# A change to a kernel

A Trainium2 kernel in raw Bass for eight cores. Each change is traced through the code before it is run; then its result is given, and at the end why.

## The inputs

From the reference program:

~~~python
kernel_name = 'mk_adj_resnorm_d2_adj_256_ad6de9'
~~~

The reference program's inputs, by name, type and shape, before any split over the cores:

~~~text
x: float32 [16, 1024, 256]
adj: float32 [16, 1024, 1024]
L0_gnn_W1: float32 [5, 256, 512]
L0_gnn_b1: float32 [5, 512]
L0_gnn_W2: float32 [5, 512, 256]
L0_gnn_b2: float32 [5, 256]
L0_gnn_fusion_w: float32 [5]
L1_gnn_w_se: float32 [3, 256]
L1_gnn_b_se: float32 [3]
L1_gnn_conv1_w: float32 [256, 256, 1]
L1_gnn_bn1_g: float32 [256]
L1_gnn_bn1_b: float32 [256]
L1_gnn_bn1_m: float32 [256]
L1_gnn_bn1_v: float32 [256]
L1_gnn_conv2_w: float32 [256, 256, 17]
L1_gnn_bn2_g: float32 [256]
L1_gnn_bn2_b: float32 [256]
L1_gnn_bn2_m: float32 [256]
L1_gnn_bn2_v: float32 [256]
L1_gnn_w_msg: float32 [256, 256]
L1_gnn_b_msg: float32 [256]
L1_gnn_w_ih: float32 [768, 512]
L1_gnn_b_ih: float32 [768]
L1_gnn_w_hh: float32 [768, 256]
L1_gnn_b_hh: float32 [768]
~~~

## The kernel

This version passes the check below. Parts that the changes do not touch are left out, as marked.

~~~python
from contextlib import ExitStack
import numpy as np
import concourse.bass as bass
from concourse import mybir
P = 128
NCORES = 8
NB, N, D = 16, 1024, 256
B = NB // NCORES
DC = D // P
NT = N // P
H2 = N // 2
DH = 512
HC = DH // P
GROUPS = [list(range(25)), [0, 1, 2, 3, 4, 5, 6, 7, 8], [0, 9, 10, 11, 12, 13, 14],
          [6, 7, 8, 12, 13, 14], [3, 4, 5, 9, 10, 11]]
NG = len(GROUPS)
GN = 25
GP = 32
# ... lines 19 to 24 stand in the diff
W3 = 3 * D
# ... lines 26 to 31 left out
AX = mybir.AxisListType.X
# ... lines 33 to 37 left out
    def sem(self, name):
        return self.ctx.enter_context(self.nc.semaphore(f"{self.tag}_{name}"))
class Region:
    def __init__(self, nc, start, size):
        self.nc, self.end, self.limit = nc, start, start + size
    def sb(self, name, shape, dt=F32):
        at = self.end
        self.end += -(-4 * int(np.prod(shape[1:])) // 32) * 32
        assert self.end <= self.limit, (name, self.end - self.limit)
        return self.nc.alloc_sbuf_tensor_at(name, shape, dt, offset=at)
class Shared:
    pass
def products(nc, out, pairs, start=True, stop=True):
    last = None
    steps = [(a, b) for ah, al, bh, bl in pairs for a, b in ((ah, bh), (ah, bl), (al, bh))]
    for k, (a, b) in enumerate(steps):
        last = nc.tensor.matmul(out, a, b, start=start and k == 0, stop=stop and k == len(steps) - 1)
    return last
def whole_program(nc, t):
    with ExitStack() as ctx:
        m = Space(nc, ctx, "f")
        TAP_BYTES = 4 * DC * NPAIR * D
        STREAM_BYTES = 4 * 2 * DC * 2 * PQ
        SLOTS = 3
        at = [-(-nc.sbuf_base // 32) * 32]
        def region(size):
            at[0] += size
            return Region(nc, at[0] - size, size)
        f = Shared()
        x_place = region(2 * 4 * B * DC * N)
# ... lines 68 to 80 stand in the diff
        wlo = taps_place.sb("wlo", [P, 2, DC * 3, D], F32R)
        f.h = region(4 * 2 * DC * 4 * HQ)
        h4 = Region(nc, f.h.end, 4 * 2 * DC * 4 * HQ).sb("h4", [P, 2 * DC, 4, HQ])
# ... lines 84 to 92 left out
        sums_place = Region(nc, f.sums.end, 2 * 4 * DC * 2 * H2)
        M0 = sums_place.sb("M0", [P, DC, 2, H2])
        Y0 = sums_place.sb("Y0", [P, DC, 2, H2])
# ... lines 96 to 121 stand in the diff
        w1lo = w1_place.sb("w1lo", [P, DC, D], F32R)
# ... lines 123 to 127 left out
        ident = f.spare.sb("ident", [P, P])
        bn = f.spare.sb("bn", [P, 2, 4, DC])
        bnp = f.spare.sb("bnp", [P, 2, DC])
        scale = f.spare.sb("scale", [P, 2, DC])
        shift = f.spare.sb("shift", [P, 2, DC])
        minus_scale = f.spare.sb("minus_scale", [P, DC])
        half = f.half = f.spare.sb("half", [P, B * NT])
# ... lines 135 to 164 stand in the diff
        bag = m.sem("mean_var_done")
        fadd = m.sem("fused_added")
# ... lines 167 to 170 left out
        xhr = m.sem("x1T_hi_ready")
        xlr = m.sem("x1T_lo_ready")
        cw = m.sem("conv1_weights_split")
        c1 = m.sem("conv1_multiplied")
        hr = m.sem("h_ready")
# ... lines 176 to 199 left out
        START = {j: [(0, 0), (1, 1), (0, 3)] for j in (0, 1, 2)} | {3: [(1, 0), (0, 2), (1, 3)]}
        LAST_USE = [max(n for n, sm in enumerate(SUMS) if sm[2] == k) for k in range(ND)]
        OPS = [(n, odd, co) for n, sm in enumerate(SUMS) if n > 1 for odd in ADDS[sm[1]] for co in range(DC)]
# ... lines 203 to 209 stand in the diff
                 ((0, 1), range(0, 1), 16)]
        NU = len(UNITS)
        X1_STORES = 16 * sum(len(u[0]) for u in UNITS)
        def span(e):
            bs, ks, _n = UNITS[e]
            return slice(bs[0], bs[-1] + 1), slice(ks[0] * P, (ks[-1] + 1) * P)
        def part_of(bank, e):
# ... lines 217 to 236 stand in the diff
        f.taps_split, f.multiplied, f.streams, f.y_added, f.y_summed, f.Y_SUMS = wo, c2, dr, ya, sr, OPS_TO[NS - 1]
        nodes_sync, nodes_gpsimd, nodes_scalar, nodes_vector, nodes_tensor = nodes_stage(nc, t, m, f)
        with nc.Block() as block:
# ... lines 240 to 264 stand in the diff
                    sp.wait_ge(x1r, ready)
                    for b in bs:
                        at = slice(ks[0], ks[-1] + 1)
                        sp.dma_start(t["x1"][b][:, at, :], x1[:, b, at, :]).then_inc(x_st, 16)
                sp.wait_ge(x_st, X1_STORES)
                nodes_late()
            @block.gpsimd
# ... lines 272 to 278 stand in the diff
                def rstd_of(ph):
                    bs, ks = PHASES[ph]
                    at = (slice(None), slice(bs[0], bs[-1] + 1), slice(ks[0], ks[-1] + 1))
                    pool.wait_ge(vep, 2 * ph + 2)
                    h = half[:, 0:len(bs) * len(ks)].rearrange("p (b k) -> p b k", b=len(bs))
                    nc.gpsimd.tensor_tensor(rstd[at], veps[at], h, ALU.pow).then_inc(rst, 1)
                    pool.wait_ge(rst, 2 * ph + 1)
                    nc.gpsimd.tensor_tensor(offset[at], negmean[at], rstd[at], ALU.mult).then_inc(rst, 1)
                def sum_taps(a):
                    c = PS[a]
                    pool.wait_ge(wo, 4 * a + 1)
                    pool.dma_start(taps(c, 0), taps(c, 1), accum_op=ALU.add).then_inc(ts, 16)
                    pool.wait_ge(ts, 32 * a - 16)
                    pool.dma_start(taps(c, 0), taps(c, 2), accum_op=ALU.add).then_inc(ts, 16)
                nodes_early, nodes_late = nodes_gpsimd(pool)
                pool.wait_ge(dve, 5)
                nc.gpsimd.tensor_tensor(dpow[:, :], dsafe[:, :], ghalf[:, :], ALU.pow).then_inc(pw, 1)
                rstd_of(0)
# ... lines 297 to 303 stand in the diff
                    for b in range(B):
                        pool.wait_ge(yb, B * co + b + 1)
                        pool.dma_start(y[:, co, b, :], xlo[:, b, co, :].bitcast(F32), accum_op=ALU.add).then_inc(yi, 16)
# ... lines 307 to 310 left out
            def _(act):
# ... lines 312 to 325 left out
                def scale_x(ph):
                    act.wait_ge(rst, 2 * ph + 2)
                    for b, k in PHASE_TILES[ph]:
                        nc.scalar.activation(x1[:, b, k, :], x1[:, b, k, :], ACT.Identity, scale=rstd[:, b, k:k + 1],
                                             bias=offset[:, b, k:k + 1]).then_inc(x1r, 1)
                def high_x(e):
# ... lines 332 to 338 stand in the diff
                    for c in range(DC):
# ... lines 340 to 353 stand in the diff
                        ins = nc.scalar.activation(hT[:, k, e, :], bank[:, e * GR:(e + 1) * GR], ACT.Relu,
# ... lines 355 to 368 stand in the diff
                        if k == 0 and i == 0:
# ... lines 370 to 381 left out
                def begin_y(co, b):
                    if co == b == 0:
                        act.wait_ge(wo, 4)
                    nc.scalar.activation(y[:, co, b, :], xhi[:, b, co, :].bitcast(F32), ACT.Identity,
                                         bias=shift[:, 1, co:co + 1]).then_inc(yb, 1)
                (nodes_early, bias_s, hi_rows, exps, hi_msg, hi_A, weights_high, first_gate_weights,
# ... lines 388 to 421 stand in the diff
                for k in range(1, SLOTS):
# ... lines 423 to 453 left out
            def _(v):
# ... lines 455 to 457 left out
                def link(ins):
                    links[0] += 1
                    ins.then_inc(dve, 1)
                    v.wait_ge(dve, links[0])
                def norm(ph):
                    bs, ks = PHASES[ph]
                    at = (slice(None), slice(bs[0], bs[-1] + 1), slice(ks[0], ks[-1] + 1))
                    for b, k in PHASE_TILES[ph]:
                        nc.vector.bn_stats(stats[:, b, k, :], x1[:, b, k, :]).then_inc(bst, 1)
                    v.wait_ge(bst, TILES_TO[ph])
                    nc.vector.memset(mark[:, :], 0.0)
                    for b, k in PHASE_TILES[ph]:
                        nc.vector.bn_aggr(mv[:, b, k, :], stats[:, b, k, :]).then_inc(bag, 1)
                    v.wait_ge(bag, TILES_TO[ph])
                    nc.vector.tensor_scalar(veps[at], mv[at + (1,)], EPS, None, ALU.add).then_inc(vep, 1)
                    nc.vector.tensor_scalar(negmean[at], mv[at + (0,)], -1.0, None, ALU.mult).then_inc(vep, 1)
                def bn_coefficients():
# ... lines 475 to 479 left out
                    nc.vector.tensor_tensor(shift[:, :, :], bn[:, :, 2, :], scale[:, :, :], ALU.mult).then_inc(chain, 1)
                    v.wait_ge(chain, 3)
                    nc.vector.tensor_tensor(shift[:, :, :], bn[:, :, 1, :], shift[:, :, :], ALU.subtract).then_inc(chain, 1)
                    nc.vector.tensor_scalar(minus_scale[:, :], scale[:, 1, :], -1.0, None, ALU.mult).then_inc(chain, 1)
                def low_x(e):
# ... lines 485 to 506 stand in the diff
                    if a == 0:
                        v.wait_ge(gs, 1)
                    v.wait_ge(wo, 4 * a + 1)
                    nc.vector.tensor_tensor(taps(c, 0), taps(c, 0), taps(c, 2), ALU.add).then_inc(outer_r, 1)
# ... lines 511 to 538 left out
                def stream(k):
# ... lines 540 to 560 left out
                    elif j == 0:
                        nc.vector.tensor_tensor(to[:, :, :, lo], S[:, :, :, lo], S[:, :, :, hi], ALU.subtract).then_inc(dr, 1)
                    elif j == 1:
                        nc.vector.tensor_tensor(to[:, :, 0, lo], S[:, :, 1, lo], S[:, :, 0, hi], ALU.add)
                        nc.vector.tensor_tensor(to[:, :, 1, lo], S[:, :, 0, hi], S[:, :, 1, hi], ALU.add).then_inc(dr, 1)
                    else:
# ... lines 567 to 573 stand in the diff
                        v.wait_ge(mr0, 2 * DC)
# ... lines 575 to 577 left out
                    for odd, co in [(odd, co) for odd in ADDS[j] for co in range(DC)][ops]:
                        at = OPS.index((n, odd, co))
                        v.wait_ge(c2, DC * n + co + 1)
                        if at > 1:
                            v.wait_ge(sr, at - 1)
                        minus = j == 3 or (j == 2 and odd)
                        bank = pY[2 * (n % 2) + co][:, :]
# ... lines 585 to 591 stand in the diff
                        so_far = M0 if c == 0 and j in (0, 3) else to
                        nc.vector.tensor_tensor(to[:, co, odd, :], so_far[:, co, odd, :], bank,
                                                ALU.subtract if minus else ALU.add).then_inc(sr, 1)
                def add_up(p, co):
                    v.wait_ge(yi, 16 * B * DC)
                    v.wait_ge(sr, OPS_TO[7 if p == 0 else 3])
# ... lines 598 to 609 stand in the diff
                link(nc.vector.tensor_reduce(deg[:, :], A[:], axis=AX, op=ALU.add))
# ... lines 611 to 663 stand in the diff
                taps_low(1)
# ... lines 665 to 708 left out
            def _(pe):
                def transposes(e):
# ... lines 711 to 722 stand in the diff
                    bs, cols = span(e)
# ... lines 724 to 742 stand in the diff
                    fill = FILLS.index((step, k))
                    if fill >= 4:
                        await_read(*FILLS[fill - 4])
                def transpose_adj(k):
                    pe.wait_ge(il, 16)
                    pe.wait_ge(an, 1)
# ... lines 749 to 768 stand in the diff
                    await_read("H", k)
                    bank_free("S", k)
                    for e in range(HC):
                        ins = nc.tensor.matmul(bank_of("S", k)[0:GR, 0:D], hT[:, k, e, :], w2[k][:, e, :],
# ... lines 773 to 784 stand in the diff
# ... lines 785 to 789 left out
                    for ci in range(DC):
# ... lines 791 to 795 left out
                        for co in range(DC):
                            steps = []
                            for L in range(3):
# ... lines 799 to 803 left out
                                steps.append((whi[:, n % 2, 3 * ci + L, cs], wlo[:, n % 2, 3 * ci + L, cs], cols[0], cols[1]))
                            ins = products(nc, pY[2 * (n % 2) + co][:, :].rearrange("p (b w) -> p b w", b=B), steps,
# ... lines 806 to 826 stand in the diff
# ... lines 827 to 837 left out
def nodes_stage(nc, t, m, f):
    SR = 12
    LR = 16
    XK = 2 * DC
    xhi, xlo, y, half = f.xhi, f.xlo, f.y, f.half
# ... lines 843 to 849 left out
    rows = f.spare.sb("rows", [LR, 6])
# ... lines 851 to 867 left out
    adj = f.odd.sb("adj", [P, 4, H2])
    E = f.odd.sb("E", [P, 4, H2])
    x1 = f.odd.sb("n_x1", [P, 2, D])
# ... lines 871 to 889 left out
    ld = m.sem("n_constants_loaded")
# ... lines 891 to 894 left out
    bs = m.sem("n_biases_summed_by_dma")
# ... lines 896 to 945 left out
    NW, NM = len(WTS), 1 + DC
    wl = [m.sem(f"n_weights_staged{n}") for n in range(NW)]
# ... lines 948 to 1271 left out
        def norm(g_b, g_k):
            g = 8 * g_b + g_k
            v.wait_ge(g_p, g + 1)
            if not (first(g_b) and g_k < 2):
                v.wait_ge(o_st[g_k % 2], 64 * g_b + 16 * (g_k // 2))
            nc.vector.tensor_scalar(outt[:, g_k % 2, :], res[:, :], mv[:, 0:1], rstd[:, :],
                                    ALU.subtract, ALU.mult).then_inc(o_r, 1)
# ... lines 1279 to 1331 left out
    def tensor(pe):
# ... lines 1333 to 1436 left out
        def late():
            for b in range(B):
                body(b)
            for k in range(4, NT):
                gate_rz(B - 1, k)
# ... lines 1442 to 1448 stand in the diff
    t["x1"] = nc.dram_tensor("x1_scratch", (B, P, NT, D), F32, kind="Internal").ap()
    whole_program(nc, t)
# ... lines 1451 to 1463 stand in the diff
    rows = np.zeros((16, 6), np.float32)
    rows[0:6, 0] = 1
    rows[6:12, 1] = 1
    rows[12:14, 2] = 1
    rows[14, 0] = rows[15, 1] = 1
    rows[[0, 1, 2, 6, 7, 8], 3] = 2
    rows[[3, 4, 5, 9, 10, 11], 4] = 2
    rows[12, 3] = rows[13, 4] = 1
# ... lines 1472 to 1474 left out
def layout(i, c):
    def parts(w):
        return np.ascontiguousarray(w.reshape(-1, P, w.shape[-1]).transpose(1, 0, 2))
# ... lines 1478 to 1483 stand in the diff
    for q in range(B):
        l0_adj[q, :GN, q, :GN] = adj[q, :GN, :GN]
    bn = np.stack([np.stack([i[f"L1_gnn_bn{k}_{f}"].reshape(DC, P) for f in "gbmv"]) for k in (1, 2)])
# ... lines 1487 to 1503 stand in the diff
        "b_ih": rep(i["L1_gnn_b_ih"]), "b_hh": rep(i["L1_gnn_b_hh"]), "b_msg": rep(i["L1_gnn_b_msg"]),
    }
def kernel(**inputs):
# ... lines 1507 to 1510 left out
    for core in range(NCORES):
# ... lines 1512 to 1516 left out
    t = {k: nc.dram_tensor(f"in_{k}", in_maps[0][f"in_{k}"].shape, F32, kind="ExternalInput").ap() for k in INPUTS}
    t["out"] = nc.dram_tensor("out", (B, P, NT, D), F32, kind="ExternalOutput").ap()
    build(nc, t)
    r = run_bass_kernel_spmd(nc, in_maps, core_ids=list(range(NCORES)))
    out = np.concatenate([r.results[core]["out"] for core in range(NCORES)])
    return np.ascontiguousarray(out.transpose(0, 2, 1, 3).reshape(NB, N, D))
~~~

## The check

Each version is built for the chip and then run in the instruction-level simulator with its race detector on. The run must end, and the outputs must be finite and agree with the reference within bounds. A version can fail by a data race, a semaphore race, a deadlock, NaN or inf, wrong values, a read of memory that it has not written, or a refusal by the build. The simulator fills memory that was never written with NaN and refuses most reads of bytes that still belong to an earlier tile. The race detector takes semaphore waits and drains, with what follows from them, as order. Queue order serves between TensorE's matmuls and transposes, except in the row-tile case below; on another engine it does not order a compute instruction's write after an earlier compute instruction's read, whatever the distance. It also counts as data races, when nothing orders them, two engines on one PSUM bank and 32-partition quadrant, reads included; two matmuls from different row tiles of one tiling mode into one bank and quadrant; and two Pool instructions in which different Q7 cores both read or both write the same 16 partitions, the cores being counted from each operand's start partition. A wait on an engine's compute instruction covers its earlier compute instructions. Most reads of SBUF or PSUM bytes last written under another tensor's name are refused, padding included.

## Change 1, to the kernel above

~~~diff
--- before.py
+++ after.py
@@ -19,6 +19,8 @@
 GR = B * GP
 TAPS, PAD = 17, 8
 NPAIR = (TAPS + 1) // 2
+NL = DC * 3
+WR = P // 4
 PQ = (N + 2 * PAD) // 4
 HQ = PQ + 2
 EPS = 1e-5
@@ -68,13 +70,12 @@
         xhi = f.xhi = x_place.sb("xhi", [P, B, DC, N], F32R)
         xlo = f.xlo = x_place.sb("xlo", [P, B, DC, N], F32R)
         pair_place = region(TAP_BYTES)
-        pairs = Region(nc, pair_place.end, TAP_BYTES).sb("pairs", [P, DC, NPAIR, D])
+        pairs = Region(nc, pair_place.end, TAP_BYTES).sb("pairs", [P, 3, NL, D])
         y = f.y = Region(nc, pair_place.end, TAP_BYTES).sb("y", [P, DC, B, N])
         f.ylo = pair_place.sb("ylo", [P, DC, B, N], F32R)
-        w2_place = Region(nc, pair_place.end - 4 * DC * B * N, TAP_BYTES)
         f.even, f.odd = region(TAP_BYTES), region(TAP_BYTES)
-        even = Region(nc, f.even.end, TAP_BYTES).sb("even", [P, DC, NPAIR, D])
-        odd = Region(nc, f.odd.end, TAP_BYTES).sb("odd", [P, DC, NPAIR, D])
+        even = Region(nc, f.even.end, TAP_BYTES).sb("even", [P, 3, NL, D])
+        odd = Region(nc, f.odd.end, TAP_BYTES).sb("odd", [P, 3, NL, D])
         f.taps = region(4 * 4 * DC * 3 * D)
         taps_place = Region(nc, f.taps.end, 4 * 4 * DC * 3 * D)
         whi = taps_place.sb("whi", [P, 2, DC * 3, D], F32R)
@@ -96,26 +97,25 @@
         g = Region(nc, early_at, f.sums.end - early_at)
         x1 = Region(nc, f.sums.end, 4 * B * NT * D).sb("x1", [P, B, NT, D])
         w1 = g.sb("w1", [P, NG, DC, DH])
-        w2 = [(g if k == 0 else w2_place).sb(f"w2_{k}", [P, HC, D])[:, :, :] for k in range(NG)]
-        x0T = g.sb("x0T", [P, DC, GR])
-        small = g.sb("small", [GR, 2 * NG * GR + GR + 2 * NG])
+        w2 = [g.sb(f"w2_{k}", [P, HC, D])[:, :, :] for k in range(NG)]
+        x0 = g.sb("x0", [GR, D])
+        small = g.sb("small", [GR, 2 * NG * GR + GR])
         gmask, geye = [small[:, k * NG * GR:(k + 1) * NG * GR].rearrange("p (g n) -> p g n", g=NG) for k in range(2)]
-        adj0, member, fw = [small[:, 2 * NG * GR + a:2 * NG * GR + b] for a, b in (
-            (0, GR), (GR, GR + NG), (GR + NG, GR + 2 * NG))]
+        adj0 = small[:, 2 * NG * GR:2 * NG * GR + GR]
+        fw_all = g.sb("fw", [P, NG])
+        fw = fw_all[:, :]
         b1 = g.sb("b1", [P, NG, HC])
-        b2 = g.sb("b2", [GP, NG, D])
         A = g.sb("A", [GR, NG, GR])
-        nadjT = g.sb("nadjT", [GR, NG, GR])
+        nadjT = g.sb("nadjT", [GR + 1, NG, GR])
+        zT = g.sb("zT", [P, DC, NG * GR])
         deg, deg0, dsafe, dpow, dhave, dinv, ghalf = [g.sb(n, [GR, NG]) for n in (
             "deg", "deg0", "dsafe", "dpow", "dhave", "dinv", "ghalf")]
-        wmax, wsum, wrec = [g.sb(n, [GR, 1]) for n in ("wmax", "wsum", "wrec")]
-        wexp, wsm, wmem = [g.sb(n, [GR, NG]) for n in ("wexp", "wsm", "wmem")]
-        sup1 = g.sb("sup1", [GR, NG, DH])
+        wmax, wsum, wrec = [g.sb(n, [P, 1]) for n in ("wmax", "wsum", "wrec")]
+        wexp, wsm = [g.sb(n, [P, NG]) for n in ("wexp", "wsm")]
         hT = Region(nc, f.taps.end + 3 * 4 * DC * 3 * D, 4 * DC * 3 * D).sb("hT", [P, NG, HC, GR])
-        sup2 = Region(nc, f.taps.end + 2 * 4 * DC * 3 * D, 4 * DC * 3 * D).sb("sup2", [GR, NG, D])
-        pre = g.sb("pre", [GP, 2, B, D])
-        act2 = g.sb("act2", [GP, 2, B, D])
-        fused = g.sb("fused", [GP, B, D])
+        sup2 = Region(nc, f.taps.end + 2 * 4 * DC * 3 * D, 4 * DC * 3 * D).sb("sup2", [GR + 1, NG, D])
+        act2 = g.sb("act2", [P, 2, DC * GR])
+        fusedT = g.sb("fusedT", [P, DC, B, P])
         w1_place = Region(nc, f.taps.end + 4 * DC * 3 * D, 4 * DC * 3 * D)
         w1stage = w1_place.sb("w1stage", [P, DC, D])
         w1hi = w1_place.sb("w1hi", [P, DC, D], F32R)
@@ -135,30 +135,32 @@
         pY = [m.bank(f"pY{k}") for k in range(4)]
         pT = [m.bank(f"pT{k}") for k in range(2)]
         pH = [m.bank(f"pH{k}") for k in range(2)]
-        ld = m.sem("x0T_loaded")
+        ld = m.sem("x0_loaded")
         gl = m.sem("group_constants_loaded")
         il = m.sem("ident_loaded")
-        x_ld = [m.sem(f"x_loaded{k}") for k in range(4)]
+        x_ld = [m.sem(f"x_loaded{k}") for k in range(5)]
         cl = m.sem("conv_constants_loaded")
         w1l = [m.sem(f"w1_loaded{k}") for k in range(NG)]
         w2l = [m.sem(f"w2_loaded{k}") for k in range(NG)]
         b1l = m.sem("b1_loaded")
-        b2l = m.sem("b2_loaded")
-        wl = m.sem("taps_loaded")
+        b2l = m.sem("group_rows_loaded")
+        wl = [m.sem(f"taps_loaded{k}") for k in range(3)]
         x_st = m.sem("x1_stored")
         hset = m.sem("half_set")
         pads = m.sem("pads_zeroed")
+        fz = m.sem("fused_zeroed")
         dve = m.sem("dve_chain")
         pw = m.sem("degree_powered")
         an = m.sem("adj_rows_normed")
         tr = m.sem("adj_transposed")
         nt = m.sem("nadjT_ready")
         wm = m.sem("fusion_max")
+        sm = m.sem("fusion_weights_ready")
         we = m.sem("fusion_exp")
         gm = m.sem("group_multiplied")
         gr = m.sem("group_bank_read")
         om = m.sem("group_out_multiplied")
-        orr = m.sem("group_out_read")
+        fm = m.sem("group_fused_transposed")
         ar = m.sem("group_out_weighted")
         fr_g = m.sem("group_fused")
         bst = m.sem("bn_stats_done")
@@ -203,7 +205,8 @@
         OPS_TO = [sum(o[0] <= n for o in OPS) for n in range(NS)]
         STREAM_AT = {LAST_USE[k - SLOTS] + 1: k for k in range(SLOTS, ND)}
         DW = PQ - 1
-        PHASES = [((0,), range(4, 8)), ((1,), range(4, 8)), ((0, 1), range(1, 4)), ((0, 1), range(0, 1))]
+        PHASES = [((0,), range(4, 8)), ((1,), range(4, 8)), ((0,), range(1, 4)), ((1,), range(1, 4)), ((0, 1), range(0, 1))]
+        NPH = len(PHASES)
         PHASE_TILES = [[(b, k) for b in bs for k in ks] for bs, ks in PHASES]
         TILES_TO = [sum(len(p) for p in PHASE_TILES[:n + 1]) for n in range(len(PHASES))]
         UNITS = [((0,), range(4, 8), 4), ((1,), range(4, 8), 8), ((0,), range(1, 4), 11), ((1,), range(1, 4), 14),
@@ -217,20 +220,18 @@
             bs, ks, _n = UNITS[e]
             return bank[:, 0:len(bs) * len(ks) * P].rearrange("p (b w) -> p b w", b=len(bs))
         def taps(c, i):
-            if c == 1:
-                return pairs[:].rearrange("p c k n -> p (c k) n")[:, i::3, :]
-            return (even, odd)[c // 2][:].rearrange("p c k n -> p (c k) n")[:, i::3, :]
+            return {0: even, 1: pairs, 2: odd}[c][:, i]
         def tap_source(n):
             c, j, _k = SUMS[n]
             return taps(c, {0: 0, 3: 2, 1: 2 if n < 4 else 0, 2: 1}[j]), j in (1, 2)
-        FILLS = [(w[0], int(w[1])) for w in "U0 U1 T0 U2 U3 U4 H0 H1 S0 H2 S1 O0 H3 S2 O1 H4 S3 O2 S4 O3 O4".split()]
-        ACT_FILLS = [w for w in FILLS if w[0] in "UHS"]
+        FILLS = [(w[0], int(w[1])) for w in "T0 Z0 Z1 H0 H1 H2 H3 H4 S0 S1 O0 S2 O1 S3 O2 S4 O3 O4 F0".split()]
+        ACT_FILLS = [w for w in FILLS if w[0] in "ZHS"]
         def bank_of(step, k):
             return pY[FILLS.index((step, k)) % 4]
-        def x_bank(e, ci):
-            return pY[ci] if e in (2, 4) else pT[ci]
-        def h_bank(e, c):
-            return pY[2 + c] if e % 2 else pH[c]
+        def by_node(x):
+            return x.rearrange("p (q w r) -> p q w r", q=DC * B, r=4)
+        def by_place():
+            return fusedT[:].rearrange("p c b (r w) -> p (c b) w r", r=4)[:, :, 0:GP // 4, :]
         def all_groups(x):
             return x[:, :].unsqueeze(2).to_broadcast([GR, NG, GR])
         f.NS, f.ND, f.pY, f.pT, f.pH = NS, ND, pY, pT, pH
@@ -240,25 +241,29 @@
             @block.sync
             def _(sp):
                 def load_x(e):
-                    q, nh = e % 2, 1 - e // 2
-                    sp.dma_start(x1[:, q, 4 * nh:4 * nh + 4, :], t["x"][q][:, 4 * nh:4 * nh + 4, :]).then_inc(x_ld[e], 16)
-                sp.dma_start(x0T[:], t["l0_xT"]).then_inc(ld, 16)
+                    bs, ks = PHASES[e]
+                    bs, ks = slice(bs[0], bs[-1] + 1), slice(ks[0], ks[-1] + 1)
+                    sp.dma_start(x1[:, bs, ks, :], t["x"][:, bs, ks, :]).then_inc(x_ld[e], 16)
+                def load_w2(k):
+                    sp.dma_start(w2[k], t["l0_w2"][:, k]).then_inc(w2l[k], 16)
+                sp.dma_start(small[:], t["l0_small"]).then_inc(gl, 16)
+                sp.dma_start(x0[:], t["l0_x"]).then_inc(ld, 16)
                 for k in range(NG):
                     sp.dma_start(w1[:, k], t["l0_w1"][:, k]).then_inc(w1l[k], 16)
-                    if k == 0:
-                        sp.dma_start(small[:], t["l0_small"]).then_inc(gl, 16)
                 load_x(0)
                 sp.dma_start(w1stage[:], t["conv1_w"]).then_inc(cl, 16)
                 sp.dma_start(bn[:], t["bn"]).then_inc(cl, 16)
-                for k in range(NG):
-                    sp.dma_start(w2[k], t["l0_w2"][:, k]).then_inc(w2l[k], 16)
-                    if k == 0:
-                        sp.dma_start(b2[:], t["l0_b2"]).then_inc(b2l, 16)
-                for e in range(1, 4):
-                    load_x(e)
-                for i in range(DC):
-                    sp.dma_start(even[:, i, :, :], t["conv2_w"][:, i, 0::2, :]).then_inc(wl, 16)
-                    sp.dma_start(odd[:, i, 0:TAPS // 2, :], t["conv2_w"][:, i, 1::2, :]).then_inc(wl, 16)
+                load_x(1)
+                for k in range(3):
+                    load_w2(k)
+                load_x(2)
+                load_w2(3)
+                load_x(4)
+                load_x(3)
+                load_w2(4)
+                for i in (0, 2, 1):
+                    sp.dma_start(even[:, i], t["conv2_w"][:, 0, i]).then_inc(wl[i], 16)
+                    sp.dma_start(odd[:, i], t["conv2_w"][:, 1, i]).then_inc(wl[i], 16)
                 nodes_early, nodes_late = nodes_sync(sp)
                 nodes_early()
                 for bs, ks, ready in UNITS:
@@ -272,7 +277,7 @@
             def _(pool):
                 nc.gpsimd.memset(ghalf[:, :], -0.5).then_inc(hset, 1)
                 nc.gpsimd.memset(half[:, :], -0.5).then_inc(hset, 1)
-                nc.gpsimd.memset(odd[:, :, NPAIR - 1, :], 0.0).then_inc(pads, 1)
+                nc.gpsimd.memset(fusedT[:], 0.0).then_inc(fz, 1)
                 nc.gpsimd.memset(h4[:, :, :, 0:PAD // 4], 0.0).then_inc(pads, 1)
                 nc.gpsimd.memset(h4[:, :, :, (PAD + N) // 4:HQ], 0.0).then_inc(pads, 1)
                 pool.wait_ge(hset, 2)
@@ -297,7 +302,7 @@
                 pool.wait_ge(chain, 1)
                 nc.gpsimd.tensor_tensor(bnp[:].rearrange("p a c -> p (a c)"), scale[:].rearrange("p a c -> p (a c)"),
                                         half[:, 0:2 * DC], ALU.pow).then_inc(pows, 1)
-                for ph in range(1, 4):
+                for ph in range(1, NPH):
                     rstd_of(ph)
                 sum_taps(1)
                 for co in range(DC):
@@ -332,7 +337,7 @@
                     bs, cols = span(e)
                     for ci in range(DC):
                         act.wait_ge(xt, DC * e + ci + 1)
-                        nc.scalar.copy(xhi[:, bs, ci, cols], part_of(x_bank(e, ci), e)).then_inc(xhr, 1)
+                        nc.scalar.copy(xhi[:, bs, ci, cols], part_of(pT[ci], e)).then_inc(xhr, 1)
                 def relu_h(e):
                     bs, cols = span(e)
                     at = slice((PAD + cols.start) // 4, (PAD + cols.stop) // 4)
@@ -340,14 +345,15 @@
                         if e == 0:
                             act.wait_ge(chain, 4)
                         act.wait_ge(c1, DC * e + c + 1)
-                        nc.scalar.activation(h4[:, 2 * c + bs.start:2 * c + bs.stop, :, at],
-                                             part_of(h_bank(e, c), e).rearrange("p b (w r) -> p b r w", r=4), ACT.Relu,
-                                             scale=scale[:, 0, c:c + 1], bias=shift[:, 0, c:c + 1]).then_inc(hr, 1)
+                        nc.scalar.activation(
+                            h4[:, 2 * c + bs.start:2 * c + bs.stop, :, at].rearrange("p b r (k w) -> p b r k w", w=WR),
+                            part_of(pH[c], e).rearrange("p b (k r w) -> p b r k w", r=4, w=WR), ACT.Relu,
+                            scale=scale[:, 0, c:c + 1], bias=shift[:, 0, c:c + 1]).then_inc(hr, 1)
                 def await_fill(step, k):
                     act.wait_ge(gm, ACT_FILLS.index((step, k)) + 1)
                     return bank_of(step, k)
-                def read_sup1(k):
-                    nc.scalar.copy(sup1[:, k, :], await_fill("U", k)[0:GR, :]).then_inc(gr, 1)
+                def read_z(c):
+                    nc.scalar.copy(zT[:, c, :], await_fill("Z", c)[:, 0:NG * GR]).then_inc(gr, 1)
                 def relu_group(k):
                     bank = await_fill("H", k)
                     for e in range(HC):
@@ -355,14 +361,16 @@
                                                    bias=b1[:, k, e:e + 1])
                     ins.then_inc(gr, 1)
                 def read_sup2(k):
-                    nc.scalar.copy(sup2[:, k, :], await_fill("S", k)[0:GR, 0:D]).then_inc(gr, 1)
-                read_group = {"U": read_sup1, "H": relu_group, "S": read_sup2}
+                    nc.scalar.copy(sup2[0:GR, k, :], await_fill("S", k)[0:GR, 0:D]).then_inc(gr, 1)
                 def weight_out(k):
-                    act.wait_ge(orr, k + 1)
+                    act.wait_ge(om, k + 1)
+                    if k == 0:
+                        act.wait_ge(fz, 1)
                     if k >= 3:
-                        act.wait_ge(fr_g, k - 1)
-                    out = fused if k == 0 else act2[:, k % 2]
-                    nc.scalar.activation(out[:, :, :], pre[:, k % 2], ACT.Relu, scale=wmem[0:GP, k:k + 1]).then_inc(ar, 1)
+                        act.wait_ge(fr_g, k - 2)
+                    out = by_place() if k == 0 else by_node(act2[:, k % 2])
+                    nc.scalar.activation(out, by_node(bank_of("O", k)[:, 0:DC * GR]), ACT.Relu,
+                                         scale=wsm[:, k:k + 1]).then_inc(ar, 1)
                 def high_d(k):
                     a = k % SLOTS
                     for i in range(DC):
@@ -388,34 +396,43 @@
                  nodes_late) = nodes_scalar(act)
                 act.dma_start(ident[:], t["ident"]).then_inc(il, 16)
                 act.dma_start(b1[:], t["l0_b1"]).then_inc(b1l, 16)
+                act.dma_start(fw_all[:], t["l0_fw"]).then_inc(b1l, 16)
+                act.dma_start(nadjT[GR:GR + 1], t["l0_member"]).then_inc(b2l, 16)
+                act.dma_start(sup2[GR:GR + 1], t["l0_b2"]).then_inc(b2l, 16)
                 act.wait_ge(wm, 1)
                 nc.scalar.activation(wexp[:, :], fw, ACT.Exp, bias=wmax[:, :], accum_out=wsum[:, :]).then_inc(we, 1)
-                act.wait_ge(b1l, 16)
-                for step, k in ACT_FILLS:
-                    read_group[step](k)
-                    if step == "S" and k >= 2:
-                        weight_out(k - 2)
-                    if (step, k) == ("U", 4):
-                        act.wait_ge(cl, 32)
-                        nc.scalar.copy(w1hi[:], w1stage[:]).then_inc(cw, 1)
-                    if (step, k) == ("H", 0):
-                        scale_x(0)
-                    if (step, k) == ("H", 4):
-                        scale_x(1)
-                    if (step, k) == ("S", 3):
-                        high_x(0)
+                act.wait_ge(b1l, 32)
+                for c in range(DC):
+                    read_z(c)
+                for k in range(NG):
+                    relu_group(k)
+                act.wait_ge(cl, 32)
+                nc.scalar.copy(w1hi[:], w1stage[:]).then_inc(cw, 1)
+                scale_x(0)
+                read_sup2(0)
+                high_x(0)
+                scale_x(1)
+                read_sup2(1)
+                act.wait_ge(sm, 1)
+                weight_out(0)
+                relu_h(0)
+                read_sup2(2)
+                weight_out(1)
                 high_x(1)
+                read_sup2(3)
+                weight_out(2)
+                scale_x(2)
+                relu_h(1)
+                high_x(2)
+                read_sup2(4)
                 weight_out(3)
                 weight_out(4)
-                scale_x(2)
-                relu_h(0)
-                high_x(2)
                 scale_x(3)
+                relu_h(2)
                 high_x(3)
-                relu_h(1)
+                scale_x(4)
+                relu_h(3)
                 high_x(4)
-                relu_h(2)
-                relu_h(3)
                 relu_h(4)
                 high_d(0)
                 taps_high(1)
@@ -485,22 +502,15 @@
                     bs, cols = span(e)
                     for ci in range(DC):
                         v.wait_ge(xhr, DC * e + ci + 1)
-                        nc.vector.tensor_tensor(xlo[:, bs, ci, cols], part_of(x_bank(e, ci), e), xhi[:, bs, ci, cols].bitcast(F32),
+                        nc.vector.tensor_tensor(xlo[:, bs, ci, cols], part_of(pT[ci], e), xhi[:, bs, ci, cols].bitcast(F32),
                                                 ALU.subtract).then_inc(xlr, 1)
-                def bias_out(k):
-                    v.wait_ge(om, k + 1)
-                    if k >= 2:
-                        v.wait_ge(ar, k - 1)
-                    nc.vector.tensor_tensor(pre[:, k % 2], bank_of("O", k)[0:GP, :].rearrange("p (b d) -> p b d", b=B),
-                                            b2[:, k, :].unsqueeze(1).to_broadcast([GP, B, D]), ALU.add).then_inc(orr, 1)
                 def add_out(k):
-                    if k == 0:
-                        return
                     v.wait_ge(ar, k + 1)
                     if k > 1:
                         v.wait_ge(fr_g, k - 1)
-                    nc.vector.tensor_tensor(fused[:, :, :], fused[:, :, :], act2[:, k % 2], ALU.add).then_inc(fr_g, 1)
+                    nc.vector.tensor_tensor(by_place(), by_place(), by_node(act2[:, k % 2]), ALU.add).then_inc(fr_g, 1)
                 def sum_pairs(i):
+                    v.wait_ge(wl[i], 32)
                     nc.vector.tensor_tensor(taps(1, i), taps(0, i), taps(2, i), ALU.add).then_inc(gs, 1)
                 def outer_taps(a):
                     c = PS[a]
@@ -567,7 +577,9 @@
                         nc.vector.tensor_tensor(to[:, :, 0, lo], S[:, :, 0, hi], S[:, :, 1, lo], ALU.subtract)
                         nc.vector.tensor_tensor(to[:, :, 1, lo], S[:, :, 1, hi], S[:, :, 0, hi], ALU.subtract).then_inc(dr, 1)
                 def y_part(co, p, odd):
-                    return y[:, co, :, :].rearrange("p b (w r) -> p b w r", r=4)[:, :, :, 2 * odd + p]
+                    return y[:, co, :, :].rearrange("p b (k r w) -> p (b k) r w", r=4, w=WR)[:, :, 2 * odd + p, :]
+                def by_tile(x):
+                    return x.rearrange("p (q w) -> p q w", w=WR)
                 def sums(n, ops=slice(None)):
                     c, j, _k = SUMS[n]
                     if n == 2:
@@ -585,7 +597,7 @@
                         if c == 2:
                             view = y_part(co, 1, odd)
                             nc.vector.scalar_tensor_tensor(
-                                view, bank.rearrange("p (b w) -> p b w", b=B),
+                                view, by_tile(bank),
                                 minus_scale[:, co:co + 1] if minus else scale[:, 1, co:co + 1], view,
                                 ALU.mult, ALU.add).then_inc(sr, 1)
                             continue
@@ -598,12 +610,15 @@
                     for odd in range(2):
                         view = y_part(co, p, odd)
                         ins = nc.vector.scalar_tensor_tensor(
-                            view, (Y0, M0)[p][:, co, odd, :].rearrange("p (b w) -> p b w", b=B), scale[:, 1, co:co + 1], view,
+                            view, by_tile((Y0, M0)[p][:, co, odd, :]), scale[:, 1, co:co + 1], view,
                             ALU.mult, ALU.add)
                     ins.then_inc(ya, 1)
                 def last_sums(n):
                     if n < 4:
                         sums(NS - 1, slice(n, n + 1))
+                v.wait_ge(b1l, 32)
+                link(nc.vector.tensor_reduce(wrec[:, :], fw, axis=AX, op=ALU.max))
+                nc.vector.tensor_scalar(wmax[:, :], wrec[:, :], -1.0, None, ALU.mult).then_inc(wm, 1)
                 v.wait_ge(gl, 16)
                 link(nc.vector.tensor_tensor(A[:], adj0.unsqueeze(1).to_broadcast([GR, NG, GR]), gmask, ALU.mult))
                 link(nc.vector.tensor_tensor(A[:], A[:], geye, ALU.add))
@@ -611,53 +626,47 @@
                 link(nc.vector.tensor_scalar(deg0[:, :], deg[:, :], 0.0, None, ALU.is_equal))
                 link(nc.vector.tensor_tensor(dsafe[:, :], deg[:, :], deg0[:, :], ALU.add))
                 link(nc.vector.tensor_scalar(dhave[:, :], deg0[:, :], -1.0, 1.0, ALU.mult, ALU.add))
-                link(nc.vector.tensor_reduce(wrec[:, :], fw, axis=AX, op=ALU.max))
-                nc.vector.tensor_scalar(wmax[:, :], wrec[:, :], -1.0, None, ALU.mult).then_inc(wm, 1)
                 v.wait_ge(pw, 1)
                 link(nc.vector.tensor_tensor(dinv[:, :], dpow[:, :], dhave[:, :], ALU.mult))
                 nc.vector.tensor_tensor(A[:], A[:], all_groups(dinv), ALU.mult).then_inc(an, 1)
                 v.wait_ge(tr, 1)
-                nc.vector.tensor_tensor(nadjT[:], bank_of("T", 0)[0:GR, 0:NG * GR].rearrange("p (g n) -> p g n", g=NG),
+                nc.vector.tensor_tensor(nadjT[0:GR], bank_of("T", 0)[0:GR, 0:NG * GR].rearrange("p (g n) -> p g n", g=NG),
                                         all_groups(dinv), ALU.mult).then_inc(nt, 1)
                 v.wait_ge(we, 1)
                 link(nc.vector.reciprocal(wrec[:, :], wsum[:, :]))
-                link(nc.vector.tensor_scalar(wsm[:, :], wexp[:, :], wrec[:, :], None, ALU.mult))
-                link(nc.vector.tensor_tensor(wmem[:, :], wsm[:, :], member, ALU.mult))
+                nc.vector.tensor_scalar(wsm[:, :], wexp[:, :], wrec[:, :], None, ALU.mult).then_inc(sm, 1)
                 v.wait_ge(x_ld[0], 16)
                 norm(0)
                 bn_coefficients()
                 v.wait_ge(cw, 1)
                 nc.vector.tensor_tensor(w1lo[:], w1stage[:], w1hi[:].bitcast(F32), ALU.subtract).then_inc(cw, 1)
-                v.wait_ge(b2l, 16)
-                for k in range(NG):
-                    bias_out(k)
-                    if k:
-                        add_out(k - 1)
-                    if k == 0:
-                        v.wait_ge(x_ld[1], 16)
-                        norm(1)
-                    if k == 1:
-                        for e in (2, 3):
-                            v.wait_ge(x_ld[e], 16)
-                        norm(2)
-                    if k == 2:
-                        low_x(0)
+                v.wait_ge(x_ld[1], 16)
+                norm(1)
+                low_x(0)
+                v.wait_ge(x_ld[2], 16)
+                norm(2)
+                add_out(1)
                 low_x(1)
-                add_out(NG - 1)
-                v.wait_ge(fr_g, NG - 1)
-                nc.vector.tensor_tensor(x1[0:GN, :, 0, :], x1[0:GN, :, 0, :], fused[0:GN], ALU.add).then_inc(fadd, 1)
+                add_out(2)
+                v.wait_ge(x_ld[3], 16)
+                norm(3)
+                low_x(2)
+                add_out(3)
+                add_out(4)
+                v.wait_ge(fm, 1)
+                v.wait_ge(x_ld[4], 16)
+                nc.vector.tensor_tensor(x1[:, :, 0, :], x1[:, :, 0, :], bank_of("F", 0)[:, :].rearrange("p (b d) -> p b d", b=B),
+                                        ALU.add).then_inc(fadd, 1)
                 v.wait_ge(fadd, 1)
-                norm(3)
-                v.wait_ge(wl, 32 * DC)
-                v.wait_ge(gm, len(ACT_FILLS))
+                norm(4)
+                low_x(3)
+                v.wait_ge(wl[0], 32)
                 nc.vector.tensor_tensor(taps(1, 0), taps(0, 0), taps(2, 0), ALU.add).then_inc(gs0, 1)
-                low_x(2)
-                low_x(3)
                 v.wait_ge(gs0, 1)
                 nc.vector.tensor_copy(whi[:, 0], tap_source(0)[0]).then_inc(wh, 1)
                 low_x(4)
                 taps_low(0)
-                v.wait_ge(pads, 3)
+                v.wait_ge(pads, 2)
                 stream(0)
                 sum_pairs(2)
                 v.wait_ge(gs, 1)
@@ -711,12 +720,10 @@
                     bs, ks, ready = UNITS[e]
                     pe.wait_ge(x1r, ready)
                     for ci in range(DC):
-                        if e == 2:
-                            pe.wait_ge(orr, NG)
-                        elif e:
-                            pe.wait_ge(xlr, DC * max(0, e - 2) + ci + 1)
+                        if e:
+                            pe.wait_ge(xlr, DC * (e - 1) + ci + 1)
                         for at, (b, k) in enumerate((b, k) for b in bs for k in ks):
-                            ins = nc.tensor.transpose(x_bank(e, ci)[:, at * P:(at + 1) * P],
+                            ins = nc.tensor.transpose(pT[ci][:, at * P:(at + 1) * P],
                                                       x1[:, b, k, ci * P:(ci + 1) * P], ident[:, :])
                         ins.then_inc(xt, 1)
                 def conv1(e):
@@ -724,19 +731,17 @@
                     pe.wait_ge(cw, 2)
                     pe.wait_ge(xlr, DC * e + DC)
                     for c in range(DC):
-                        if e == 1:
-                            pe.wait_ge(orr, NG)
-                        if e > 1:
-                            pe.wait_ge(hr, DC * (e - 2) + c + 1)
+                        if e:
+                            pe.wait_ge(hr, DC * (e - 1) + c + 1)
                         cs = slice(c * P, (c + 1) * P)
-                        products(nc, part_of(h_bank(e, c), e), [
+                        products(nc, part_of(pH[c], e), [
                             (w1hi[:, i, cs], w1lo[:, i, cs], xhi[:, bs, i, cols], xlo[:, bs, i, cols])
                             for i in range(DC)]).then_inc(c1, 1)
                 def await_read(step, k):
                     if step == "T":
                         pe.wait_ge(nt, 1)
                     elif step == "O":
-                        pe.wait_ge(orr, k + 1)
+                        pe.wait_ge(ar, k + 1)
                     else:
                         pe.wait_ge(gr, ACT_FILLS.index((step, k)) + 1)
                 def bank_free(step, k):
@@ -749,20 +754,21 @@
                     for k in range(NG):
                         ins = nc.tensor.transpose(bank_of("T", 0)[0:GR, k * GR:(k + 1) * GR], A[:, k, :], ident[0:GR, 0:GR])
                     ins.then_inc(tr, 1)
-                def project(k):
+                def aggregate(c):
+                    pe.wait_ge(ld, 16)
+                    pe.wait_ge(nt, 1)
+                    bank_free("Z", c)
+                    nc.tensor.matmul(bank_of("Z", c)[:, 0:NG * GR], x0[:, c * P:(c + 1) * P],
+                                     nadjT[0:GR].rearrange("p g n -> p (g n)"), start=True, stop=True).then_inc(gm, 1)
+                def hidden(k):
                     pe.wait_ge(w1l[k], 16)
-                    bank_free("U", k)
-                    for c in range(DC):
-                        ins = nc.tensor.matmul(bank_of("U", k)[0:GR, :], x0T[:, c, :], w1[:, k, c, :],
-                                               start=c == 0, stop=c == DC - 1)
-                    ins.then_inc(gm, 1)
-                def hidden(k):
-                    pe.wait_ge(nt, 1)
-                    await_read("U", k)
+                    if k == 0:
+                        await_read("Z", DC - 1)
                     bank_free("H", k)
                     for e in range(HC):
-                        ins = nc.tensor.matmul(bank_of("H", k)[:, e * GR:(e + 1) * GR], sup1[:, k, e * P:(e + 1) * P],
-                                               nadjT[:, k, :], start=True, stop=True)
+                        for c in range(DC):
+                            ins = nc.tensor.matmul(bank_of("H", k)[:, e * GR:(e + 1) * GR], w1[:, k, c, e * P:(e + 1) * P],
+                                                   zT[:, c, k * GR:(k + 1) * GR], start=c == 0, stop=c == DC - 1)
                     ins.then_inc(gm, 1)
                 def support(k):
                     pe.wait_ge(w2l[k], 16)
@@ -773,12 +779,22 @@
                                                start=e == 0, stop=e == HC - 1)
                     ins.then_inc(gm, 1)
                 def group_out(k):
+                    if k == 0:
+                        pe.wait_ge(b2l, 32)
                     await_read("S", k)
                     bank_free("O", k)
+                    for c in range(DC):
+                        ins = nc.tensor.matmul(bank_of("O", k)[:, c * GR:(c + 1) * GR], sup2[:, k, c * P:(c + 1) * P],
+                                               nadjT[:, k, :], start=True, stop=True)
+                    ins.then_inc(om, 1)
+                def fuse(k):
+                    pe.wait_ge(fr_g, NG - 1)
+                    bank_free("F", k)
                     for b in range(B):
-                        ins = nc.tensor.matmul(bank_of("O", k)[0:GP, b * D:(b + 1) * D], nadjT[:, k, b * GP:(b + 1) * GP],
-                                               sup2[:, k, :], start=True, stop=True)
-                    ins.then_inc(om, 1)
+                        for c in range(DC):
+                            ins = nc.tensor.transpose(bank_of("F", k)[:, b * D + c * P:b * D + (c + 1) * P],
+                                                      fusedT[:, c, b, :], ident[:, :])
+                    ins.then_inc(fm, 1)
                 def conv2(n):
                     c, j, k = SUMS[n]
                     a = k % SLOTS
@@ -806,21 +822,31 @@
                                            start=ci == 0, stop=ci == DC - 1)
                             if ci == DC - 1:
                                 ins.then_inc(c2, 1)
-                pe.wait_ge(ld, 16)
-                fill = {"U": project, "T": transpose_adj, "H": hidden, "S": support, "O": group_out}
-                for step, k in FILLS:
-                    fill[step](k)
-                    if (step, k) == ("H", 4):
-                        transposes(0)
-                    if (step, k) == ("O", 3):
-                        transposes(1)
+                transpose_adj(0)
+                for c in range(DC):
+                    aggregate(c)
+                for k in range(NG):
+                    hidden(k)
+                support(0)
+                transposes(0)
+                support(1)
+                group_out(0)
                 conv1(0)
+                support(2)
+                group_out(1)
+                transposes(1)
+                support(3)
+                group_out(2)
                 conv1(1)
                 transposes(2)
+                support(4)
+                group_out(3)
+                group_out(4)
+                fuse(0)
+                conv1(2)
                 transposes(3)
-                conv1(2)
+                conv1(3)
                 transposes(4)
-                conv1(3)
                 conv1(4)
                 multiply_s, multiply_rows, dist, multiply_msg, nodes_late = nodes_tensor(pe)
                 for n in range(NS):
@@ -1442,7 +1468,7 @@
                 gate_n(B - 1, k)
         return multiply_s, multiply_rows, dist, multiply_msg, late
     return sync, gpsimd, scalar, vector, tensor
-INPUTS = ["x", "adjT", "l0_xT", "l0_small", "ident", "l0_w1", "l0_b1",
+INPUTS = ["x", "adjT", "l0_x", "l0_fw", "l0_member", "l0_small", "ident", "l0_w1", "l0_b1",
           "l0_w2", "l0_b2", "conv1_w", "conv2_w", "bn", "w_ih", "w_hh", "w_msg", "w_se", "b_se", "sel",
           "rows", "b_ih", "b_hh", "b_msg"]
 def build(nc, t):
@@ -1451,13 +1477,13 @@
 def constants():
     gmask = np.zeros((GR, NG, GR), np.float32)
     geye = np.zeros((GR, NG, GR), np.float32)
-    member = np.zeros((GR, NG), np.float32)
+    member = np.zeros((1, NG, GR), np.float32)
     for g, idx in enumerate(GROUPS):
         for q in range(B):
             rows = GP * q + np.array(idx)
             gmask[np.ix_(rows, [g], rows)] = 1
             geye[rows, g, rows] = 1
-            member[rows, g] = 1
+            member[0, g, rows] = 1
     sel = np.zeros((SK, P), np.float32)
     sel[np.arange(12), np.arange(12)] = 1
     sel[SQ:SQ + 3, 12:16] = -1
@@ -1478,6 +1504,8 @@
     def rep(v, rows=P):
         return np.ascontiguousarray(np.broadcast_to(v, (rows,) + v.shape))
     x, adj = i["x"], i["adj"]
+    taps = np.zeros((D, 2 * NPAIR, D), np.float32)
+    taps[:, :TAPS] = i["L1_gnn_conv2_w"].transpose(1, 2, 0)
     l0_x = np.zeros((B, GP, D), np.float32)
     l0_x[:, :GN] = x[:, :GN]
     l0_adj = np.zeros((B, GP, B, GP), np.float32)
@@ -1487,17 +1515,17 @@
     w_se = np.concatenate([i["L1_gnn_w_se"].T] * 4, axis=1)
     b_se = np.concatenate([i["L1_gnn_b_se"]] * 4)
     return {
-        "x": np.ascontiguousarray(x.reshape(B, NT, P, D).transpose(0, 2, 1, 3)),
-        "adjT": np.ascontiguousarray(adj.transpose(0, 2, 1).reshape(B, NT, P, N).transpose(0, 2, 1, 3)),
-        "l0_xT": np.ascontiguousarray(l0_x.reshape(GR, DC, P).transpose(2, 1, 0)),
-        "l0_small": np.concatenate([c["l0_gmask"].reshape(GR, -1), c["l0_geye"].reshape(GR, -1), l0_adj.reshape(GR, GR),
-                                    c["l0_member"], rep(i["L0_gnn_fusion_w"], GR)], axis=1),
+        "x": np.ascontiguousarray(x.reshape(B, NT, WR, 4, D).transpose(3, 2, 0, 1, 4).reshape(P, B, NT, D)),
+        "adjT": np.ascontiguousarray(adj.reshape(B, NT, WR, 4, NT, WR, 4).transpose(0, 6, 5, 4, 1, 3, 2).reshape(B, P, NT, N)),
+        "l0_x": l0_x.reshape(GR, D),
+        "l0_fw": rep(i["L0_gnn_fusion_w"]),
+        "l0_small": np.concatenate([c["l0_gmask"].reshape(GR, -1), c["l0_geye"].reshape(GR, -1), l0_adj.reshape(GR, GR)], axis=1),
         "l0_w1": np.ascontiguousarray(i["L0_gnn_W1"].reshape(NG, DC, P, DH).transpose(2, 0, 1, 3)),
         "l0_w2": np.ascontiguousarray(i["L0_gnn_W2"].reshape(NG, HC, P, D).transpose(2, 0, 1, 3)),
         "l0_b1": np.ascontiguousarray(i["L0_gnn_b1"].reshape(NG, HC, P).transpose(2, 0, 1)),
-        "l0_b2": rep(i["L0_gnn_b2"], GP),
+        "l0_b2": i["L0_gnn_b2"].reshape(1, NG, D),
         "conv1_w": parts(i["L1_gnn_conv1_w"][:, :, 0].T),
-        "conv2_w": np.ascontiguousarray(i["L1_gnn_conv2_w"].transpose(1, 2, 0).reshape(DC, P, TAPS, D).transpose(1, 0, 2, 3)),
+        "conv2_w": np.ascontiguousarray(taps.reshape(DC, P, 3, 3, 2, D).transpose(1, 4, 3, 0, 2, 5).reshape(P, 2, 3, NL, D)),
         "bn": np.ascontiguousarray(bn.transpose(3, 0, 1, 2)),
         "w_ih": parts(i["L1_gnn_w_ih"].T), "w_hh": parts(i["L1_gnn_w_hh"].T), "w_msg": parts(i["L1_gnn_w_msg"].T),
         "w_se": parts(w_se), "b_se": b_se.reshape(-1, 1),
~~~

### Trace

1. The diff, hunk by hunk.
 - Constants: `NL = 6`, `WR = 32`.
 - Layout: `pairs`, `even` and `odd` become `[P, 3, NL, D]`; 3*6 = 18 = DC*NPAIR, so the size is the same.
 - `g` region: `w2` moves wholly into `g`. `x0`, `fw`, `zT` and `fusedT` are new. `nadjT` and `sup2` gain row 64. `act2` is full height. `pre`, `fused`, `sup1`, `b2` and `wmem` go.
 - Semaphores: `wl` becomes three, `x_ld` five; `fz`, `sm` and `fm` are added, `orr` removed.
 - `PHASES` becomes five; `FILLS` is T0 Z0 Z1 H0-4 S0 S1 O0 S2 O1 S3 O2 S4 O3 O4 F0.
 - SP: new load order. Pool: `memset(fusedT)` replaces the `odd` pad.
 - ACT: `read_z`, new `weight_out`, new order.
 - DVE: the `wrec` reduce moves to the front; `bias_out` goes; `add_out` acts on `by_place()`.
 - PE: `aggregate`, `hidden`, `group_out`, `fuse`, new order.
 - Host arrays: permuted and zero padded.

2. PSUM rotation. FILLS indices: T0=0, Z0=1, Z1=2, H0=3, ..., H4=7, S0=8, S1=9, O0=10, S2=11, O1=12, S3=13, O2=14, S4=15, O3=16, O4=17, F0=18. PE issues them in this order. H1 takes bank 0 and awaits T0 by `nt`. O0 takes bank 2 and awaits H3, gr >= 6. F0 takes bank 2 and awaits O2, ar >= 3. Each refill awaits the reader of the fill four earlier.

3. ACT counts. ACT_FILLS is Z0 Z1 H0-4 S0-4, 12 entries, and `gm` and `gr` are incremented in that order. Last: S4 has index 11, `gm` >= 12. Consistent.

4. Could `act2` be overwritten early? `weight_out(3)` writes slot 1 after `fr_g` >= 1, which `add_out(1)` gives; `weight_out(4)` writes slot 0 after `fr_g` >= 2, from `add_out(2)`. `fusedT` is zeroed by Pool under `fz`, and `weight_out(0)` waits on it. `add_out(1)` waits `ar` >= 2, which covers `weight_out(0)`. Closed by `act.wait_ge(fr_g, k - 2)`.

5. Transposes and conv1. `transposes(e)` waits `xlr` >= 2(e-1)+ci+1, so the low split of the previous unit has read pT[ci], and it itself waited for `xhr`. `conv1(e)` waits `hr` >= 2(e-1)+c+1. UNITS readiness 4, 8, 11, 14, 16 matches phases of 4, 4, 3, 3, 2 tiles. Fits.

6. Extra row of `nadjT` and `sup2`. The DMAs write `[GR:GR + 1]` and add 32 to `b2l`; `group_out(0)` waits 32. `sup2[0:GR]` comes from `read_sup2`. The K=65 operands are both wholly written. `aggregate` uses `nadjT[0:GR]` only, after `nt`.

7. Is there a cross-queue cycle? `fuse` waits `fr_g` >= 4. That needs `add_out(4)`, behind `low_x(2)` and `norm(3)` on DVE. `low_x(2)` needs `high_x(2)`, which needs `transposes(2)`, issued before `fuse`. `high_x(2)` on ACT follows `scale_x(2)` and `relu_h(1)`; `conv1(1)` is earlier on PE and needs `low_x(1)`, before `add_out(2)`. No cycle shows.

8. The moved DVE reduce. `link` is
 `links[0] += 1; ins.then_inc(dve, 1); v.wait_ge(dve, links[0])`.
 Before, the links were: A mult 1, A add 2, deg 3, deg0 4, dsafe 5, dhave 6, wrec 7. The reader on Pool is
 `pool.wait_ge(dve, 5)` then `nc.gpsimd.tensor_tensor(dpow[:, :], dsafe[:, :], ghalf[:, :], ALU.pow)`.
 Five was exactly the write of `dsafe`. Now `link(nc.vector.tensor_reduce(wrec[:, :], fw, ...))` stands first, so wrec 1, A mult 2, A add 3, deg 4, deg0 5, dsafe 6, dhave 7. Does the diff raise Pool's constant? The Pool hunks cover the memsets and the `for ph in range(1, NPH)` loop; the `dve` wait lies between them and stays 5.

9. Does anything else order the two? The value 5 arrives when `deg0` completes. DVE then passes its own wait at 5 and starts the `dsafe` add; Pool passes its wait at 5 and reads `dsafe`. Between that wait and the read stands no other instruction. Pool's later waits come after the read, and `pw` orders DVE after Pool, not the reverse. Before the wait, only the call `nodes_gpsimd(pool)` is partly unseen; it was built for the node stage, and nothing printed in it depends on `dsafe`. Engines synchronise only through semaphores, as the Trainium skill's architecture overview says. The write of `dsafe` on DVE and the read on Pool are therefore unordered on every schedule.

10. What would the run show? If Pool arrives at once, it reads bytes of `dsafe` never written, which might be reported as a read of unwritten memory or a NaN. If Pool is held by its memsets, the values may even be right, yet the pair is still unordered. The race is present in both cases, while the bad read depends on timing.

11. Remaining places. `pads` is now 2 increments and its wait is 2. `x_ld` waits match loads 0 to 4 by phase. `wl[i]` gets 32 from two DMAs, and `sum_pairs(i)` waits 32 for it; `wl[0]` is awaited before `taps(1, 0)`. F0's bank is read by DVE after `fm` >= 1, and `transposes(4)` follows through `x1r` 16. The `g` region total cannot be formed from the printed lines.

12. Weighing: the one fault found is the stale count `pool.wait_ge(dve, 5)` after an extra link was put in front. It comes early, in the degree chain, and is certain for a detector working from semaphore order. An unwritten read or NaN is possible as a companion but depends on timing. The forecast is a data race on `dsafe` between VectorE's write and Pool's read.

Verdict before the run: it fails with a data race (chance of passing: 4 in 100).

### Result

The version failed with a data race.

~~~text
RaceCondition: Single-core race (core 0)
READ(dsafe_81) without proper synchronization with prior op WRITE(dsafe_81) which is DVE instruction #7, but this READ is only synchronized with DVE instructions through #6.
Prior Instruction I-1056 : DVE TensorTensor wait:S[f_dve_chain]>=5 out=[dt.float32@dsafe_81_set:[[5, 64], [1, 5]]] in=[dt.float32@deg_79_set:[[5, 64], [1, 5]], dt.float32@deg0_80_set:[[5, 64], [1, 5]]] op=AluOpType.add  update:S[f_dve_chain]++1
Current Instruction I-359 :  PL TensorTensor wait:S[f_dve_chain]>=5 out=[dt.float32@dpow_82_set:[[5, 64], [1, 5]]] in=[dt.float32@dsafe_81_set:[[5, 64], [1, 5]], dt.float32@ghalf_85_set:[[5, 64], [1, 5]]] op=AluOpType.pow  update:S[f_degree_powered]++1
~~~

## Trying a fix

Step 8 of the trace found this fault. The WRITE is the `dsafe` add, DVE instruction #7 and sixth link; its own `wait:S[f_dve_chain]>=5` is met by `deg0`. Pool's READ waits for the same 5, so it is covered only through #6. Pool has to wait for six.

~~~diff
--- before.py
+++ after.py
@@ -297,5 +297,5 @@
                     pool.dma_start(taps(c, 0), taps(c, 2), accum_op=ALU.add).then_inc(ts, 16)
                 nodes_early, nodes_late = nodes_gpsimd(pool)
-                pool.wait_ge(dve, 5)
+                pool.wait_ge(dve, 6)
                 nc.gpsimd.tensor_tensor(dpow[:, :], dsafe[:, :], ghalf[:, :], ALU.pow).then_inc(pw, 1)
                 rstd_of(0)
~~~

The sixth increment of `dve` comes from the `dsafe` add itself, so Pool's `pow` then follows that write. DVE reaches count 7 without needing `pw`, so the higher count adds no deadlock. No space or other count changes. The race stopped the run early, so a later fault may still be hidden: the new PE, ACT and DVE orders, the space of region `g`, the permuted arrays against left-out node-stage lines. Those matched in the trace where printed. Chance of passing: 77 in 100.

The patched version gave wrong values.

~~~text
output 0 (16, 1024, 256): relative error 1.368e+00 (under 2e-2 is asked for); farthest at (4, 988, 119): -3.000135660171509 for 5.490695953369141
~~~

### A second try, on top of the first

The first fault is gone: the run ends, and wrong values, which the race had hidden, now show. `layout` puts node 128k + 4w + r of `x` at place 32r + w of tile k, and permutes both node axes of `adjT`. `relu_h`, `y_part` and `by_place()` keep that order, and `x1` is stored in it. So `out` likely carries it through the left-out node lines. Yet `kernel` still ends with `out.transpose(0, 2, 1, 3).reshape(NB, N, D)`, which takes place p for node 128k + p. Row 988 is tile 7, place 92, r = 2, w = 28: it holds node 1010. A relative error of 1.368, near the square root of two, suits mismatched rows. The permuted `x` line set it off. The return must invert the order; undoing the layout would undo the change.

~~~diff
--- before.py
+++ after.py
@@ -1548,3 +1548,3 @@
     r = run_bass_kernel_spmd(nc, in_maps, core_ids=list(range(NCORES)))
     out = np.concatenate([r.results[core]["out"] for core in range(NCORES)])
-    return np.ascontiguousarray(out.transpose(0, 2, 1, 3).reshape(NB, N, D))
+    return np.ascontiguousarray(out.reshape(NB, 4, WR, NT, D).transpose(0, 3, 2, 1, 4).reshape(NB, N, D))
~~~

Splitting P into (4, `WR`) and ordering the axes as tile, w, r sends place 32r + w back to node 128k + 4w + r, the inverse of the `x` layout. Only host code changes, so no count, space or order on the chip moves. The tap packing, the fused rows and the bias row agree when recounted. The remaining risk is a left-out node-stage line that reads or stores in another order, or a check that takes its output without this return. Chance of passing: 88 in 100.

The patched version passed the check.

The run confirms both patches together; nothing was run on a chip. The new count adds no order beyond the `dsafe` write, and the return line restores the node order. Neither gives up a part of the change. That `out` carries the order through the left-out node lines was a guess, which the pass bears out. The first forecast says the permuted arrays "matched in the trace where printed": step 1 only notes that they are permuted, and no step compares them with the return line. The space of region `g` did not match there either: step 11 leaves it open.

## Why change 1 failed

An absolute wait on one engine's counted chain covers a write of that engine only if the count takes in the increment of that write or of a later instruction on the same engine. Before the change the `wrec` reduce came after `dhave`, so `dsafe` was link 5 and Pool's constant was exact. The Trainium skill's architecture overview states that engines run in parallel and synchronize only through semaphores. A chip could therefore raise stale or half-written `dsafe` to the power and spoil the adjacency normalisation (not run).

The second rule concerns layout: where the output still carries an order that the host gave the inputs, that order has to be undone once, in the kernel's stores or on the host. Before the change `x` was split into tile and partition with the nodes in order, and the old return line was the exact inverse of that split. The first patched version, run with the old return line, came back without a race but with wrong values; with the inverse of the new order in its place it passed.

The trace in hindsight. The forecast of the trace was right about the race. Steps 8 and 9 decided it and hold. The trace missed the second fault: step 1 notes that the host arrays are permuted, and no step asks whether the return line of `kernel`, which the diff leaves unchanged, undoes the permutation. Steps 11 and 12 therefore stop with one fault found where the code holds two, and the run with only the race mended showed the other as wrong values. The message settles step 10's doubt for the first run: the unordered pair is reported, rather than a NaN or an unwritten read. Step 9 touched partly unseen node code ahead of the wait; the wait and the read stand next to each other in print, and the message, which has the read synchronized only through #6, shows that nothing ahead of them orders the pair either. Step 11 left the space total of `g` open for lack of lines; the runs got past the build, and the patched version passed.

To carry over. When a change moves or adds a counted instruction in a semaphore chain, renumber the chain and compare every other engine's absolute wait on it, including waits that the diff does not show. When a change permutes the host's inputs, look for the line that undoes the order on the output.
